# A change to a kernel

A Trainium2 kernel in Tile for eight cores. Each change is traced through the code before it is run; then its result is given, and at the end why.

## The inputs

From the reference program:

~~~python
kernel_name = 'mk_adj_preln_d1_adj_r2_9347f2'
_drawn_inputs = setup_float32
def setup_float32(seed: int=0):
    np.random.seed(seed)
    _w = jnp.asarray
    def _rec_inputs():
        import jax
        import jax.numpy as jnp
        _gk = jax.random.key(0)
        x = 7.22e-05 + 1 * jax.random.normal(jax.random.fold_in(_gk, 1), (32, 256, 512), jnp.float32)
        _a = jax.random.bernoulli(jax.random.fold_in(_gk, 2), 0.0078125, (32, 256, 256))
        _a = jnp.logical_or(_a, jnp.swapaxes(_a, -1, -2))
        _a = jnp.logical_or(_a, jnp.eye(256, dtype=bool))
        _af = _a.astype(jnp.float32)
        _af = _af * jax.random.uniform(jax.random.fold_in(_gk, 3), (32, 256, 256), jnp.float32, 0.05, 4.42607)
        adj = _af
        return (x, adj)
    x, adj = _rec_inputs()
    def _L0_gnn_setup():
        import jax, jax.numpy as jnp
        import numpy as np
        NUM_HEADS = 16
        key = jax.random.key(0)
        ks = jax.random.split(key, 7)
        B, N, D = (16, 256, 512)
        return {'x': jax.random.normal(ks[0], (B, N, D), dtype=jnp.float32), 'spatial_encoding': jax.random.normal(ks[1], (B, N, N), dtype=jnp.float32), 'edge_encoding': jax.random.normal(ks[2], (B, N, N), dtype=jnp.float32), 'Wq': jax.random.normal(ks[3], (D, D), dtype=jnp.float32) * D ** (-0.5), 'Wk': jax.random.normal(ks[4], (D, D), dtype=jnp.float32) * D ** (-0.5), 'Wv': jax.random.normal(ks[5], (D, D), dtype=jnp.float32) * D ** (-0.5), 'Wo': jax.random.normal(ks[6], (D, D), dtype=jnp.float32) * D ** (-0.5)}
    _L0_gnn_all = _L0_gnn_setup()
    _L0_gnn_in = {k: v for k, v in _L0_gnn_all.items() if k in ('Wq', 'Wk', 'Wv', 'Wo')}
    del _L0_gnn_all
    return {'x': x, 'adj': adj, 'L0_gnn_Wq': _L0_gnn_in['Wq'], 'L0_gnn_Wk': _L0_gnn_in['Wk'], 'L0_gnn_Wv': _L0_gnn_in['Wv'], 'L0_gnn_Wo': _L0_gnn_in['Wo']}
def setup_float32(seed=0):
    import zlib
    import numpy as np
    out = dict(_drawn_inputs(seed))
    spreads = {}
    factors = {'L0_gnn_Wq': 3.433, 'L0_gnn_Wk': 3.386}
    for name, (base, spread) in spreads.items():
        noise = np.random.default_rng([zlib.crc32(name.encode()), seed]).standard_normal(out[name].shape)
        drawn = base * np.exp(spread * noise) if base else spread * noise
        out[name] = jnp.asarray(drawn.astype(out[name].dtype))
    for name, factor in factors.items():
        out[name] = (out[name] * factor).astype(out[name].dtype)
    return out
def setup_inputs():
    return {k: jnp.asarray(v).astype(jnp.bfloat16) for k, v in setup_float32(0).items()}
~~~

## The kernel

This version passes the check below.

~~~python
from concourse import bass, mybir
from concourse.masks import make_identity
from concourse.libnrt import (
    PhysicalAddress,
    get_dma_mask_from_physical,
    logical_to_physical_core_id,
)
A = mybir.ActivationFunctionType
ALU = mybir.AluOpType
ET = mybir.EngineType
BF = mybir.dt.bfloat16
F32 = mybir.dt.float32
NB = 4
D = 512
N = 256
H = 16
SCALE = 512.0 ** -0.5
EPS = 1e-5
R_LO, R_HI = 1e-30, 1e6
BIAS_LO, BIAS_HI = 1e-30, 900.0
FLAGS = 18
def input_shard_spec():
    return {}
def _to_rank0(arm):
    base = arm.logical - arm.logical % 8
    dst = logical_to_physical_core_id(base)
    pa = PhysicalAddress.from_phys(dst, node_id=arm.node_id_4)
    return pa, get_dma_mask_from_physical(arm.pa.phys, dst)
def _arrivals(arm):
    base = arm.logical - arm.logical % 8
    masks = [
        get_dma_mask_from_physical(logical_to_physical_core_id(base + q), arm.pa.phys)
        for q in range(1, 8)
    ]
    return sum(bin(m).count("1") for m in masks)
def kernel(tc, ins, outs):
    nc = tc.nc
    x, adj, out = ins["x"], ins["adj"], outs[0]
    wq, wk, wv, wo = (ins["L0_gnn_" + n] for n in ("Wq", "Wk", "Wv", "Wo"))
    outv = out.rearrange("(r b) (c p) d -> p r b c d", b=NB, p=128)
    with (
        tc.sbuf_pool(name="const", bufs=1) as cp,
        tc.sbuf_pool(name="work", bufs=2) as wp,
        tc.sbuf_pool(name="small", bufs=4) as sp,
        tc.psum_pool(name="ps_s", bufs=2) as ps_s,
        tc.psum_pool(name="ps_o", bufs=1) as ps_o,
        tc.psum_pool(name="ps_m", bufs=3) as ps_m,
    ):
        land = [cp.tile([128, 7, D + FLAGS * (i == 7)], BF, name=f"land{i}") for i in range(8)]
        xs = [cp.tile([128, 2, D], BF, name=f"x{b}") for b in range(NB)]
        ad = [cp.tile([128, 2, N], BF, name=f"adj{b}") for b in range(NB)]
        wraw = {n: cp.tile([128, m, D], BF, name="raw_" + n) for n, m in (("q", 2), ("k", 2))}
        vpart_raw = cp.tile([128, 2, 128], BF, name="vpart_raw")
        vpart = cp.tile([128, 2, 128], BF, name="vpart")
        wvT = cp.tile([128, 4, D], BF, name="wvT")
        part_raw = cp.tile([128, 4, 128], BF, name="part_raw")
        part = cp.tile([128, 4, 128], BF, name="part")
        parts = cp.tile([128, 8, 4, 128], BF, name="parts")
        def load_w(eng, n, t, lo=0, hi=4):
            eng.dma_start(
                out=wraw[n][:, lo:hi, :],
                in_=t[lo * 128:hi * 128, :].rearrange("(c p) d -> p c d", p=128),
            )
        def load_x(eng, b, r, lo=0, hi=2):
            eng.dma_start(
                out=xs[b][:, lo:hi, :],
                in_=x[r * NB + b, lo * 128:hi * 128, :].rearrange("(c p) d -> p c d", p=128),
            )
        def load_adj(eng, b, r):
            eng.dma_start(out=ad[b][:], in_=adj[r * NB + b].rearrange("(c p) d -> p c d", p=128))
        def load_block(dst, t, r):
            d, e = r // 2 * 128, r % 2 * 256
            nc.sync.dma_start(out=dst, in_=t[e:e + 256, d:d + 128].rearrange("(c p) d -> p c d", p=128))
        def load_part(r):
            load_block(vpart_raw[:], wv, r)
            g, t, d = 2 + r // 4, (wq, wk)[r // 2 % 2], r % 2 * 256
            nc.sync.dma_start(
                out=part_raw[:, 0:2, :].rearrange("p a b -> p (a b)"), in_=t[g * 128:(g + 1) * 128, d:d + 256]
            )
            load_block(part_raw[:, 2:4, :], wo, r)
        for arm in tc.SwitchCoreId([ET.SP, ET.Activation], n=128):
            r = arm.logical % 8
            load_x(nc.sync, 0, r, 0, 1)
            load_w(nc.scalar, "q", wq, 0, 1)
            load_x(nc.sync, 0, r, 1, 2)
            load_w(nc.scalar, "k", wk, 0, 1)
            load_part(r)
            load_w(nc.sync, "q", wq, 1, 2)
            load_w(nc.scalar, "k", wk, 1, 2)
            load_adj(nc.sync, 0, r)
            load_x(nc.sync, 1, r)
        warm = cp.tile([128, D], BF, name="warm")
        nc.vector.memset(warm[:], 0.0)
        ident = cp.tile([128, 128], BF, name="ident")
        make_identity(nc, ident[:])
        half = cp.tile([128, 2, 1], F32, name="half")
        nc.gpsimd.memset(half[:], -0.5)
        nc.gpsimd.memset(land[7][:, :, D:], 1.0)
        ones = cp.tile([128, 1], BF, name="ones")
        nc.gpsimd.memset(ones[:], 1.0)
        vs = [cp.tile([128, 2, H, 33], BF, name=f"v{b}") for b in range(2)]
        for t in vs:
            nc.gpsimd.memset(t[:, :, :, 32:33], 1.0)
        wqkT = [cp.tile([128, 2, 4, 128], BF, name=f"wqkT{g}") for g in range(2)]
        def qk_weight(g, i, d):
            if g < 2:
                return wqkT[g][:, i, d, :]
            return parts[:, (g - 2) * 4 + i * 2 + d // 2, d % 2, :]
        def wo_weight(g, lo=0, hi=2):
            return parts[:, 2 * g + lo:2 * g + hi, 2:4, :].rearrange("p r a b -> p r (a b)")
        def evac(eng, dst, src):
            if eng is nc.scalar:
                eng.activation(dst, src, A.Copy)
            else:
                eng.tensor_copy(dst, src)
        def transpose_rows(dst, n, g):
            for d in range(4):
                nc.tensor.transpose(dst[:, d, :], wraw[n][:, g, d * 128:(d + 1) * 128], ident[:])
        def transpose_qk_pe(g, pool, tag):
            pt = pool.tile([128, 2, 4, 128], BF, name="pt_w", tag=tag)
            for i, n in enumerate("qk"):
                transpose_rows(pt[:, i], n, g)
            return pt
        def transpose_qk(g, eng):
            evac(eng, wqkT[g][:], transpose_qk_pe(g, ps_m, "m")[:])
        def row_stats(src, mv):
            st = sp.tile([128, 6], F32, name="st")
            nc.vector.bn_stats(st[:], src)
            nc.vector.bn_aggr(mv, st[:])
        mvs = {}
        def rsqrt(mv, n):
            rstd = sp.tile([128, n, 1], F32, name="rstd")
            nc.vector.tensor_scalar(out=rstd[:], in0=mv[:, :, 1:2], scalar1=EPS, scalar2=None, op0=ALU.add)
            nc.gpsimd.tensor_tensor(out=rstd[:], in0=rstd[:], in1=half[:, 0:n], op=ALU.pow)
            return rstd
        def layernorm_stats(b, c):
            if c == 0:
                mvs[b] = sp.tile([128, 2, 2], F32, name="mv")
            row_stats(xs[b][:, c, :], mvs[b][:, c, :])
        def layernorm(b):
            xh = wp.tile([128, 2, D], BF, name="xh")
            layernorm_stats(b, 1)
            mv = mvs[b]
            rstd = rsqrt(mv, 2)
            shift = sp.tile([128, 2, 1], F32, name="shift")
            nc.gpsimd.tensor_tensor(out=shift[:], in0=mv[:, :, 0:1], in1=rstd[:], op=ALU.mult)
            nc.gpsimd.tensor_scalar(out=shift[:], in0=shift[:], scalar1=-1.0, scalar2=None, op0=ALU.mult)
            for c in range(2):
                nc.gpsimd.tensor_scalar(
                    out=xh[:, c, :], in0=xs[b][:, c, :], scalar1=rstd[:, c, :], scalar2=shift[:, c, :],
                    op0=ALU.mult, op1=ALU.add,
                )
            return xh
        def first_layernorm():
            mvs, rstds, xhs = [], [], []
            for c in range(2):
                mv = sp.tile([128, 1, 2], F32, name="mv0")
                row_stats(xs[0][:, c, :], mv[:, 0, :])
                mvs.append(mv)
                rstds.append(rsqrt(mv, 1))
            def apply(c):
                t = wp.tile([128, D], BF, name="xh0")
                nc.vector.tensor_scalar(
                    out=t[:], in0=xs[0][:, c, :], scalar1=mvs[c][:, 0, 0:1], scalar2=rstds[c][:, 0, :],
                    op0=ALU.subtract, op1=ALU.mult,
                )
                xhs.append(t)
            apply(0)
            return xhs, lambda: apply(1)
        def h_transpose(b, xh, hT=None):
            pt = ps_m.tile([128, 4, N], BF, name="pt_h", tag="m")
            for d in range(4):
                for c in range(2):
                    nc.tensor.transpose(pt[:, d, c * 128:(c + 1) * 128], xh[:, c, d * 128:(d + 1) * 128], ident[:])
            if hT is None:
                hT = wp.tile([128, 4, N], BF, name="hT")
            nc.vector.tensor_scalar(out=hT[:], in0=pt[:], scalar1=0.0, scalar2=None, op0=ALU.max)
            return hT
        def first_h_half(c, xh, hT):
            pt = ps_m.tile([128, 4, 128], BF, name="pt_h0", tag="m")
            for d in range(4):
                nc.tensor.transpose(pt[:, d, :], xh[:, d * 128:(d + 1) * 128], ident[:])
            nc.vector.tensor_scalar(
                out=hT[:, :, c * 128:(c + 1) * 128], in0=pt[:], scalar1=0.0, scalar2=None, op0=ALU.max
            )
        def edge(b):
            pt = ps_m.tile([128, 2, N], BF, name="pt_a", tag="m")
            for m in range(2):
                for c in range(2):
                    nc.tensor.transpose(pt[:, m, c * 128:(c + 1) * 128], ad[b][:, c, m * 128:(m + 1) * 128], ident[:])
            E = wp.tile([128, 2, N], BF, name="E")
            nc.scalar.activation(E[:], pt[:], A.Exp, scale=2.0)
            return E
        def values(b, m, hT, eng=None):
            pv = ps_m.tile([128, D], F32, name="pv", tag="m")
            for d in range(4):
                nc.tensor.matmul(
                    pv[:], hT[:, d, m * 128:(m + 1) * 128], wvT[:, d, :], start=d == 0, stop=d == 3
                )
            evac(eng or (nc.scalar, nc.vector)[m], vs[b % 2][:, m, :, 0:32], pv[:].rearrange("p (h e) -> p h e", h=H))
        def first_qk_half(c, hT, pq, qk):
            cs = slice(c * 128, (c + 1) * 128)
            for i in range(2):
                for d in range(4):
                    nc.tensor.matmul(
                        pq[:, i, :], wqkT[0][:, i, d, :], hT[:, d, cs], start=d == 0, stop=d == 3
                    )
            nc.scalar.activation(qk[:, :, cs], pq[:], A.Copy)
        def qk_proj(b, g, hT, eng=None):
            pq = ps_m.tile([128, 2, N], F32, name="pq", tag="m")
            for i in range(2):
                for d in range(4):
                    nc.tensor.matmul(pq[:, i, :], qk_weight(g, i, d), hT[:, d, :], start=d == 0, stop=d == 3)
            qk = wp.tile([128, 2, N], BF, name="qk", bufs=6)
            evac(eng or nc.scalar, qk[:], pq[:])
            return qk
        def scores(qk):
            ss = [ps_s.tile([128, 2, 2, N], F32, name="s", tag="s") for _ in range(2)]
            for m in range(2):
                for h in range(4):
                    j = 32 * h
                    nc.tensor.matmul(
                        ss[h // 2][:, h % 2, m, :], qk[j:j + 32, 1, m * 128:(m + 1) * 128], qk[j:j + 32, 0, :],
                        start=True, stop=True, tile_position=(j, 0),
                    )
            ps = []
            for t in ss:
                p = wp.tile([128, 2, 2, N], BF, name="p", bufs=4)
                nc.scalar.activation(p[:], t[:], A.Exp, scale=SCALE)
                ps.append(p)
            return ps
        def scores_half(qks, c):
            ss = [ps_s.tile([128, 2, 2, 2, 128], F32, name="sh", tag="s") for _ in range(2)]
            for gi, t in enumerate(qks):
                for m in range(2):
                    for h in range(4):
                        j = 32 * h
                        nc.tensor.matmul(
                            ss[h // 2][:, h % 2, gi, m, :], t[j:j + 32, 1, m * 128:(m + 1) * 128],
                            t[j:j + 32, 0, c * 128:(c + 1) * 128], start=True, stop=True, tile_position=(j, 0),
                        )
            ps = []
            for t in ss:
                p = wp.tile([128, 2, 2, 2, 128], BF, name="p", bufs=4)
                nc.scalar.activation(p[:], t[:], A.Exp, scale=SCALE)
                ps.append(p)
            return ps
        def weight(p, E):
            pe = wp.tile([128, 2, 2, N], BF, name="pe", bufs=5)
            nc.vector.tensor_tensor(
                out=pe[:], in0=p[:], in1=E[:].unsqueeze(1).to_broadcast([128, 2, 2, N]), op=ALU.mult
            )
            return pe
        def weight_half(p, E, c):
            pe = wp.tile([128, 4, 2, 128], BF, name="pe", bufs=5)
            nc.vector.tensor_tensor(
                out=pe[:], in0=p[:].rearrange("p h g m n -> p (h g) m n"),
                in1=E[:, :, c * 128:(c + 1) * 128].unsqueeze(1).to_broadcast([128, 4, 2, 128]), op=ALU.mult,
            )
            return pe
        def attend(b, g, pr, pe, po):
            for i in range(2):
                hh = pr * 2 + i
                for c in range(2):
                    for m in range(2):
                        nc.tensor.matmul(
                            po[:, c, hh, :], pe[:, i, m, c * 128:(c + 1) * 128],
                            vs[b % 2][:, m, g * 4 + hh, :], start=m == 0, stop=m == 1,
                        )
        def attend_half(b, g, pr, pe, po):
            for i in range(2):
                for gi in range(2):
                    h = pr * 2 + i
                    for m in range(2):
                        nc.tensor.matmul(
                            po[:, gi, h, :], pe[:, i * 2 + gi, m, :], vs[b % 2][:, m, (g + gi) * 4 + h, :],
                            start=m == 0, stop=m == 1,
                        )
        rall = cp.tile([128, NB * 4, 2, 4], F32, name="rall")
        def normalize(u, po, dst):
            r = rall[:, u]
            nc.vector.reciprocal(r, po[:, :, :, 32])
            nc.vector.tensor_tensor(
                out=dst, in0=po[:, :, :, 0:32], in1=r.unsqueeze(3).to_broadcast([128, 2, 4, 32]), op=ALU.mult
            )
        asum = cp.tile([128, NB * 2], F32, name="asum")
        def bias_range(b):
            for c in range(2):
                t = wp.tile([128, N], BF, name="sq")
                nc.scalar.activation(t[:], ad[b][:, c, :], A.Square, accum_out=asum[:, 2 * b + c:2 * b + c + 1])
        sane = cp.tile([128, 2], F32, name="sane")
        def inside(out, v, lo, hi):
            n = v.shape[1]
            a1 = sp.tile([128, 64], F32, name="a1")
            nc.vector.tensor_scalar(out=a1[:, 0:n], in0=v, scalar1=lo, scalar2=None, op0=ALU.is_ge)
            nc.vector.scalar_tensor_tensor(
                out=a1[:, 0:n], in0=v, scalar=hi, in1=a1[:, 0:n], op0=ALU.is_le, op1=ALU.mult
            )
            nc.vector.tensor_reduce(out=out, in_=a1[:, 0:n], axis=mybir.AxisListType.X, op=ALU.min)
        def rows(u0, u1):
            return rall[:, u0:u1].rearrange("p u c h -> p (u c h)")
        def check_bias():
            inside(sane[:, 0:1], asum[:], BIAS_LO, BIAS_HI)
        def check_early():
            s2 = sp.tile([128, 1], F32, name="s2")
            inside(s2[:], rows(0, 8), R_LO, R_HI)
            nc.vector.tensor_tensor(out=sane[:, 1:2], in0=sane[:, 0:1], in1=s2[:], op=ALU.mult)
        def check_middle(dst):
            s3 = sp.tile([128, 1], F32, name="s3")
            inside(s3[:], rows(8, 14), R_LO, R_HI)
            nc.vector.tensor_tensor(out=dst, in0=sane[:, 1:2], in1=s3[:], op=ALU.mult)
        def check_late(dst):
            v = rows(14, 16)
            ge = sp.tile([128, 16], F32, name="ge")
            nc.vector.tensor_scalar(out=ge[:], in0=v, scalar1=R_LO, scalar2=None, op0=ALU.is_ge)
            nc.vector.scalar_tensor_tensor(
                out=dst, in0=v, scalar=R_HI, in1=ge[:], op0=ALU.is_le, op1=ALU.mult
            )
        def o_transpose(osb, c, oT):
            pt = ps_m.tile([128, 4, 128], BF, name="pt_o", tag="m")
            for g in range(4):
                nc.tensor.transpose(pt[:, g, :], osb[:, c, g, :], ident[:])
            nc.vector.tensor_copy(oT[:, c], pt[:])
        def project(b, c, oT, res, how):
            py = ps_m.tile([128, D], F32, name="py", tag="m")
            if how == "pe":
                nc.tensor.matmul(py[:], ident[:], xs[b][:, c, :], start=True, stop=False)
            for g in range(4):
                nc.tensor.matmul(
                    py[:], oT[:, c, g, :], wo_weight(g), start=g == 0 and how != "pe", stop=g == 3
                )
            if how == "dve":
                nc.vector.tensor_tensor(out=res, in0=py[:], in1=xs[b][:, c, :], op=ALU.add)
            elif how == "pe":
                evac(nc.scalar, res, py[:])
            else:
                y = wp.tile([128, D], F32, name="y")
                evac(nc.scalar, y[:], py[:])
                nc.gpsimd.tensor_tensor(out=res, in0=y[:], in1=xs[b][:, c, :], op=ALU.add)
        sent = []
        def deliver(cc, i, res):
            b, c = divmod(i, 2)
            sent.append(res)
            for arm in tc.SwitchCoreId([ET.Pool, ET.SP], n=128):
                r = arm.logical % 8
                if r == 0:
                    cc.wait_inc(cc.sems[i], _arrivals(arm), acquire=[land[i][:]])
                    nc.sync.dma_start(out=outv[:, 0, b, c, :], in_=res[:, 0:D])
                    nc.sync.dma_start(out=outv[:, 1:8, b, c, :], in_=land[i][:, :, 0:D])
                else:
                    pa, mask = _to_rank0(arm)
                    cc.remote_dma(
                        land[i][:, r - 1, :], res[:], remote_sem=cc.sems[i],
                        pid=pa.pnc, routing_id=pa.rid, dma_engine_mask=mask, local_sem=cc.sems[10],
                    )
        def slow_batch(i):
            xb = cp.tile([128, 2, D], BF, name="s_x")
            nc.sync.dma_start(out=xb[:], in_=x[bass.ds(i, 1)].rearrange("o (c p) d -> p (o c) d", p=128))
            ab = cp.tile([128, 2, N], BF, name="s_adj")
            nc.sync.dma_start(out=ab[:], in_=adj[bass.ds(i, 1)].rearrange("o (c p) d -> p (o c) d", p=128))
            bias = cp.tile([128, 2, N], F32, name="s_bias")
            nc.vector.tensor_scalar(out=bias[:], in0=ab[:], scalar1=2.0, scalar2=None, op0=ALU.mult)
            xn = cp.tile([128, 2, D], BF, name="s_xh")
            mv = sp.tile([128, 2, 2], F32, name="s_mv", bufs=1)
            for c in range(2):
                row_stats(xb[:, c, :], mv[:, c, :])
            rstd = rsqrt(mv, 2)
            for c in range(2):
                nc.vector.tensor_scalar(
                    out=xn[:, c, :], in0=xb[:, c, :], scalar1=mv[:, c, 0:1], scalar2=rstd[:, c, :],
                    op0=ALU.subtract, op1=ALU.mult,
                )
            ht = cp.tile([128, 4, N], BF, name="s_hT")
            h_transpose(0, xn, ht)
            v = cp.tile([128, 2, D], BF, name="s_v")
            for m in range(2):
                pv = ps_m.tile([128, D], F32, name="pv", tag="m")
                for d in range(4):
                    nc.tensor.matmul(
                        pv[:], ht[:, d, m * 128:(m + 1) * 128], wvT[:, d, :], start=d == 0, stop=d == 3
                    )
                nc.vector.tensor_copy(v[:, m, :], pv[:])
            o = cp.tile([128, 2, 4, 128], BF, name="s_o")
            ot = cp.tile([128, 2, 4, 128], BF, name="s_oT")
            for g in range(4):
                qkg = qk_proj(0, g, ht)
                for c in range(2):
                    s_ = ps_s.tile([128, 4, N], F32, name="s_s", tag="s")
                    for h in range(4):
                        j = 32 * h
                        nc.tensor.matmul(
                            s_[:, h, :], qkg[j:j + 32, 0, c * 128:(c + 1) * 128], qkg[j:j + 32, 1, :],
                            start=True, stop=True, tile_position=(j, 0),
                        )
                    a = wp.tile([128, 4, N], F32, name="s_a")
                    nc.vector.scalar_tensor_tensor(
                        out=a[:], in0=s_[:], scalar=SCALE, in1=bias[:, c, :].unsqueeze(1).to_broadcast([128, 4, N]),
                        op0=ALU.mult, op1=ALU.add,
                    )
                    top = sp.tile([128, 4, 4], F32, name="s_top")
                    nc.vector.tensor_reduce(
                        out=top[:, 0, :], in_=a[:], axis=mybir.AxisListType.X, op=ALU.max, negate=True
                    )
                    nc.vector.tensor_reduce(
                        out=top[:, 1, :], in_=a[:], axis=mybir.AxisListType.X, op=ALU.max,
                        apply_absolute_value=True,
                    )
                    w = wp.tile([128, 4, N], BF, name="s_p")
                    for h in range(4):
                        nc.scalar.activation(
                            w[:, h, :], a[:, h, :], A.Exp, bias=top[:, 0, h:h + 1], scale=1.0,
                            accum_out=top[:, 2, h:h + 1],
                        )
                    nc.vector.reciprocal(top[:, 3, :], top[:, 2, :])
                    nc.vector.scalar_tensor_tensor(
                        out=top[:, 3, :], in0=top[:, 1, :], scalar=0.0, in1=top[:, 3, :],
                        op0=ALU.is_gt, op1=ALU.mult,
                    )
                    pt = ps_m.tile([128, 4, 2, 128], BF, name="s_pt", tag="m")
                    for h in range(4):
                        for m in range(2):
                            nc.tensor.transpose(pt[:, h, m, :], w[:, h, m * 128:(m + 1) * 128], ident[:])
                    wt = wp.tile([128, 4, 2, 128], BF, name="s_wt")
                    nc.vector.tensor_copy(wt[:], pt[:])
                    po = ps_o.tile([128, 4, 32], F32, name="s_po", tag="o")
                    for h in range(4):
                        j = g * 128 + h * 32
                        for m in range(2):
                            nc.tensor.matmul(
                                po[:, h, :], wt[:, h, m, :], v[:, m, j:j + 32], start=m == 0, stop=m == 1
                            )
                    nc.vector.tensor_tensor(
                        out=o[:, c, g, :].rearrange("p (h e) -> p h e", h=4), in0=po[:],
                        in1=top[:, 3, :].unsqueeze(2).to_broadcast([128, 4, 32]), op=ALU.mult,
                    )
            for c in range(2):
                o_transpose(o, c, ot)
                py = ps_m.tile([128, D], F32, name="py", tag="m")
                for g in range(4):
                    nc.tensor.matmul(py[:], ot[:, c, g, :], wo_weight(g), start=g == 0, stop=g == 3)
                y = wp.tile([128, D], BF, name="s_y")
                nc.vector.tensor_tensor(out=y[:], in0=py[:], in1=xb[:, c, :], op=ALU.add)
                nc.sync.dma_start(
                    out=out[bass.ds(i, 1), c * 128:(c + 1) * 128, :].rearrange("o p d -> p (o d)"), in_=y[:]
                )
        hT, E, qk, xh, p, pe, po, osb, oT = {}, {}, {}, {}, {}, {}, {}, {}, {}
        py = {}
        cc = None
        def f_ln0(b):
            layernorm_stats(b, 0)
        def f_ln(b):
            xh[b] = layernorm(b)
        def f_h(b):
            hT[b] = h_transpose(b, xh[b])
        def f_e(b):
            E[b] = edge(b)
        def f_qk(b, g, eng=None):
            qk[b, g] = qk_proj(b, g, hT[b], eng)
        def f_arrived(i, t):
            cc.wait_inc(cc.sems[i], arrive[i], acquire=[t[:]])
        def f_v(b, m, eng=None):
            values(b, m, hT[b], eng)
        def f_ot(b, c):
            if c == 0:
                oT[b] = wp.tile([128, 2, 4, 128], BF, name="oT")
            o_transpose(osb[b], c, oT[b])
        def f_out(b, c, how="dve"):
            res = wp.tile([128, D], BF, name="res", bufs=8)
            project(b, c, oT[b], res[:], how)
            deliver(cc, b * 2 + c, res)
        def last_ot(gs):
            b = NB - 1
            pt = ps_m.tile([128, 2, 128], BF, name="pt_l", tag="m")
            for g in gs:
                nc.tensor.transpose(pt[:, g % 2, :], osb[b][:, 1, g, :], ident[:])
            nc.vector.tensor_copy(oT[b][:, 1, gs[0]:gs[0] + 2, :], pt[:])
        def last_mm(gs):
            b = NB - 1
            if gs[0] == 0:
                for k in range(2):
                    py[k] = ps_m.tile([128, 256], F32, name=f"py{k}", tag="m")
            for k in range(2):
                cols = slice(k * 256, (k + 1) * 256)
                if gs[0] == 0:
                    nc.tensor.matmul(py[k][:], ident[:], xs[b][:, 1, cols], start=True, stop=False)
                for g in gs:
                    nc.tensor.matmul(py[k][:], oT[b][:, 1, g, :], wo_weight(g, k, k + 1), start=False, stop=g == 3)
        FULL = 4 * (NB - 1)
        U = 4 * NB
        def f_s(u):
            if u < FULL:
                p[u] = scores(qk[divmod(u, 4)])
            else:
                c, g = (u - FULL) // 2, (u - FULL) % 2 * 2
                p[u] = scores_half([qk[NB - 1, g], qk[NB - 1, g + 1]], c)
        def f_w(u, i):
            if u < FULL:
                t = weight(p[u][i], E[u // 4])
            else:
                t = weight_half(p[u][i], E[NB - 1], (u - FULL) // 2)
            pe.setdefault(u, []).append(t)
        def f_p(u, pool=ps_o, tag="o"):
            if u < FULL:
                b, g = divmod(u, 4)
                po = pool.tile([128, 2, 4, 33], F32, name="po", tag=tag)
                if g == 0:
                    osb[b] = wp.tile([128, 2, 4, 128], BF, name="osb")
                for i in range(2):
                    attend(b, g, i, pe[u][i], po)
                dst = osb[b][:, :, g, :].rearrange("p c (h e) -> p c h e", h=4)
            else:
                b, c, g = NB - 1, (u - FULL) // 2, (u - FULL) % 2 * 2
                po = pool.tile([128, 2, 4, 33], F32, name="po", tag=tag)
                if u == FULL:
                    osb[b] = wp.tile([128, 2, 4, 128], BF, name="osb")
                for i in range(2):
                    attend_half(b, g, i, pe[u][i], po)
                dst = osb[b][:, c, g:g + 2, :].rearrange("p g (h e) -> p g h e", h=4)
            normalize(u, po, dst)
        def f_check():
            check_middle(res[:, D:D + 1])
        prog = {}
        S, W, P = (lambda u: (f_s, u)), (lambda u, i: (f_w, u, i)), (lambda u: (f_p, u))
        prog[0] = [S(0), (f_qk, 0, 1, nc.vector), (f_arrived, 8, wvT), (f_v, 0, 0), W(0, 0), W(0, 1)]
        prog[1] = [S(1), (f_v, 0, 1), W(1, 0), (f_arrived, 9, parts), (f_qk, 0, 2), P(0), W(1, 1)]
        zeroth = {u: [] for u in range(16)}
        first, second = {u: [] for u in range(16)}, {u: [] for u in range(16)}
        first[2] = [(f_h, 1), (f_qk, 0, 3), (f_e, 1)]
        second[2] = [(f_ln0, 2)]
        second[3] = [(f_v, 1, 0), (f_ln, 2)]
        for b in range(1, NB):
            u = 4 * b
            first[u] = [(f_v, b, 1)]
            if b + 1 < NB:
                zeroth[u + 1] = [(f_ot, b - 1, 0), (f_ot, b - 1, 1)]
                second[u + 1] = [(f_h, b + 1), (f_out, b - 1, 0)]
                second[u + 2] = [(f_out, b - 1, 1)]
                first[u + 2] = [(f_e, b + 1)]
                second[u + 3] = [(f_v, b + 1, 0)]
                if b + 2 < NB:
                    second[u + 2].append((f_ln0, b + 2))
                    second[u + 3].append((f_ln, b + 2))
        for b, u in enumerate((4, 5, 8, 9)):
            second[u].append((bias_range, b))
        second[10].append((check_bias,))
        second[11].append((check_early,))
        for u in range(2, U):
            prog[u] = [S(u)] + zeroth[u] + [P(u - 1)] + first[u] + [W(u, 0), W(u, 1)]
            if u + 2 < FULL + 2:
                prog[u].append((f_qk, *divmod(u + 2, 4)))
            prog[u] += second[u]
        prog[12] = [
            S(12), (f_qk, 3, 2), W(12, 0), P(11), (f_qk, 3, 3), W(12, 1), (f_ot, 2, 0), (f_ot, 2, 1),
        ]
        prog[13] = [S(13), (f_v, 3, 1), (f_out, 2, 0, "pe"), W(13, 0), W(13, 1)]
        prog[14] = [S(14), P(12), (f_p, 13, ps_m, "m"), (f_out, 2, 1, "pe"), W(14, 0), W(14, 1), (f_check,)]
        prog[15] = [S(15), (f_ot, 3, 0), P(14), W(15, 0), W(15, 1), (f_out, 3, 0, "pe"), (last_ot, (0, 1))]
        with (
            tc.collective(replica_groups=[list(range(8))], shared_outs=[t[:] for t in land] + [wvT[:], parts[:]], sems=11) as cc,
            tc.manual_schedule(engines={ET.PE, ET.Activation, ET.DVE, ET.Pool}),
        ):
            wps = ps_m.tile([128, D], F32, name="wps", tag="m")
            for _ in range(7):
                nc.tensor.matmul(wps[:], warm[:, 0:128], warm[:], start=True, stop=True)
            arrive = {}
            def broadcast(i, dst, src):
                arrive[i] = cc.remote_dma_broadcast_einops(
                    dst, src, remote_sem=cc.sems[i], repeat="R p f -> S p R f",
                )
            def blocks(src, dst, name):
                pt = ps_m.tile([128, 4, 128], BF, name=name, tag="m")
                n = src.shape[1]
                for k in range(n):
                    nc.tensor.transpose(pt[:, k, :], src[:, k, :], ident[:])
                return pt[:, 0:n, :]
            xh0, rest = first_layernorm()
            pt0 = ps_s.tile([128, 2, 4, 128], BF, name="pt_w", tag="s")
            transpose_rows(pt0[:, 0], "q", 0)
            ptv = blocks(vpart_raw, vpart, "pt_v")
            transpose_rows(pt0[:, 1], "k", 0)
            evac(nc.scalar, wqkT[0][:, 0], pt0[:, 0])
            evac(nc.vector, vpart[:], ptv)
            rest()
            broadcast(
                8, wvT[:].rearrange("p d (r f) -> p (d r) f", r=2), vpart[:].rearrange("p a b -> p (a b)")
            )
            evac(nc.scalar, wqkT[0][:, 1], pt0[:, 1])
            ptp = blocks(part_raw, part, "pt_p")
            evac(nc.scalar, part[:], ptp)
            broadcast(9, parts[:].rearrange("p r a b -> p r (a b)"), part[:].rearrange("p a b -> p (a b)"))
            hT[0] = wp.tile([128, 4, N], BF, name="hT")
            first_h_half(0, xh0[0], hT[0])
            pt1 = transpose_qk_pe(1, ps_o, "o")
            first_h_half(1, xh0[1], hT[0])
            f_e(0)
            evac(nc.vector, wqkT[1][:], pt1[:])
            for t in (ad[1], xs[2], ad[2], xs[3], ad[3]):
                nc.vector.memset(t[:, 0, 0:1], 0.0)
            for arm in tc.SwitchCoreId([ET.SP], n=128):
                r = arm.logical % 8
                load_adj(nc.sync, 1, r)
                for b in (2, 3):
                    load_x(nc.sync, b, r)
                    load_adj(nc.sync, b, r)
            qk[0, 0] = wp.tile([128, 2, N], BF, name="qk", bufs=6)
            for c in range(2):
                first_qk_half(c, hT[0], ps_s.tile([128, 2, 128], F32, name="pq0", tag="s"), qk[0, 0])
            f_ln0(1)
            f_ln(1)
            res = wp.tile([128, D + FLAGS], BF, name="res_last", bufs=1)
            nc.gpsimd.memset(res[:, D:D + 2], 1.0)
            for u in range(U):
                for f, *args in prog[u]:
                    f(*args)
            f_p(U - 1)
            last_mm((0, 1))
            last_ot((2, 3))
            check_late(res[:, D + 2:])
            last_mm((2, 3))
            evac(nc.scalar, res[:, 0:256], py[0][:])
            evac(nc.vector, res[:, 256:D], py[1][:])
            deliver(cc, 7, res)
            for arm in tc.SwitchCoreId([ET.Pool], n=128):
                if arm.logical % 8:
                    _, mask = _to_rank0(arm)
                    cc.wait_inc(cc.sems[10], 8 * bin(mask).count("1"), block_collective=True,
                                acquire_for_writing=[t[:] for t in sent])
            least = sp.tile([128, 2], F32, name="least")
            nc.vector.tensor_reduce(out=least[:, 0:1], in_=land[7][:, :, D:], axis=mybir.AxisListType.XY, op=ALU.min)
            nc.vector.tensor_reduce(out=least[:, 1:2], in_=res[:, D:], axis=mybir.AxisListType.X, op=ALU.min)
            bad = sp.tile([128, 1], BF, name="bad")
            nc.vector.tensor_scalar(out=bad[:], in0=least[:, 0:1], scalar1=least[:, 1:2], scalar2=0.5,
                                    op0=ALU.mult, op1=ALU.is_lt)
            cnt = ps_o.tile([1, 1], F32, name="cnt", tag="o")
            nc.tensor.matmul(cnt[:], bad[:], ones[:], start=True, stop=True)
            count = sp.tile([1, 1], mybir.dt.int32, name="count")
            nc.vector.tensor_copy(count[:], cnt[:])
        reg = nc.values_load(
            count[:], min_val=0, max_val=128,
            skip_runtime_bounds_check_because="the value only chooses a branch",
        )
        with tc.If(reg > 0):
            with tc.For_i(0, 32) as i:
                slow_batch(i)
~~~

## The check

Each version is built for the chip and then run in the instruction-level simulator with its race detector on. The run must end, and the outputs must be finite and agree with the reference within bounds. A version can fail by a data race, a semaphore race, a deadlock, NaN or inf, wrong values, a read of memory that it has not written, or a refusal by the build. The simulator fills memory that was never written with NaN and refuses most reads of bytes that still belong to an earlier tile. Tile gives a tile its slot at its first write; tiles of one tag take their slots in the order in which the code first writes them, while other ready work may be reordered; a deadlock over slots is found when the kernel is built.

## Change 1, to the kernel above

~~~diff
--- before.py
+++ after.py
@@ -16,7 +16,7 @@
 H = 16
 SCALE = 512.0 ** -0.5
 EPS = 1e-5
-R_LO, R_HI = 1e-30, 1e6
+R_LO, R_HI = 10.0, 1e6
 BIAS_LO, BIAS_HI = 1e-30, 900.0
 FLAGS = 18
 def input_shard_spec():
~~~

### Trace

1. The diff has one hunk. `R_LO` goes from `1e-30` to `10.0`; `R_HI` stays. It feeds `check_early`, `check_middle` and `check_late`, which read `rall` and write `s2`, `sane[:, 1:2]`, `s3`, `res[:, D:D + 1]` and `res[:, D + 2:]`. No shape, tag, semaphore or pool changes.

2. Operand legality: `scalar1=R_LO` is an immediate of a VectorE `tensor_scalar` with `ALU.is_ge`, and 10.0 is as legal there as 1e-30. Closed.

3. What values does `rall` hold? `nc.vector.reciprocal(r, po[:, :, :, 32])` takes column 32, which `memset(t[:, :, :, 32:33], 1.0)` turns into the softmax denominator, a sum of 256 terms exp(score)·exp(2·adj). A zero `adj` entry gives factor 1, and each diagonal entry is at least 0.05. Reaching r >= 10 needs a sum of at most 0.1, with all 256 terms tiny. Scaled scores centre near zero, so sums are in the hundreds or more and r is below 0.01.

4. Flags: `check_early` covers units 0 to 7. `a1` becomes 0 from `is_ge`, stays 0 after the multiply by `is_le`, and the minimum is 0, so `sane[:, 1:2]` is 0. `check_middle` (8 to 13) writes 0 to `res[:, D]`, and `check_late` (14, 15) writes 16 zeros. All are finite. Previously all were 1.

5. Does the branch flip? `least[:, 1:2]` is the minimum over `res[:, D:]`, 0. On ranks 1 to 7 `land[7]` keeps its 1.0 flags; on rank 0 it receives zeros. The product is 0 and `is_lt` 0.5 gives `bad` = 1 in every partition. `cnt` is 128, within `max_val=128`. `tc.If(reg > 0)` is taken on all eight cores, and 32 trips of `slow_batch` now run that never ran before.

6. Does the collective still end? The flags are payload only; `cc.wait_inc` counts for sems 0 to 10 are untouched. No wait depends on a flag value. Closed.

7. Are the slow path's inputs written? `wvT` and `parts` were awaited by `f_arrived`; `wqkT[0]`, `wqkT[1]` and `ident` were written earlier; `xb`, `ab`, `ht`, `v`, `o` and `ot` are written in the trip before use. `top` rows 0 to 3 are each written before being read. No unwritten read appears.

8. Slow-path values: `negate=True` yields minus the maximum, used as the bias of `A.Exp`, so the exponents are at most 0. The sum is at least about 1, so the reciprocal is finite. `top[:, 1, :]`, the maximum magnitude, exceeds 0 since the diagonal bias is nonzero. Projection, residual and indices (c, then g, then h) agree with the fast path's mathematics. No wrong value is visible.

9. Slow-path PSUM layout: `s_ = ps_s.tile([128, 4, N], F32, ...)` is 4·256·4 = 4096 bytes, two banks. Head h occupies bytes 1024·h to 1024·h + 1023. So h=0 and h=1 share the first bank, h=2 and h=3 the second. The matmuls use `tile_position=(j, 0)` with j = 0, 32, 64, 96: four different row tiles, each writing all 128 partitions.

10. How does the fast path do this? `ss[h // 2][:, h % 2, m, :]` has stride 2·256·4 = 2048 bytes per head, a whole bank for each row tile; `scores_half` likewise gives 2·2·128·4 = 2048. The slow layout lacks that separation.

11. Does queue order settle it? The Trainium skill's page on PSUM says different row tiles may not access one bank at the same time, that software must synchronize them, and that such writes were measured to collide. Its TensorE page has row-tiled matmuls starting about 4 ns apart and overlapping. In-order completion does not separate them. In trip 0, g=0, c=0, the h=0 matmul streams 256 columns to bank 0 while h=1 starts into that bank. No other call lies between them, and Tile gives this pair of TensorE matmuls queue order only, no wait. The pattern repeats 8 times a batch, 256 times a core.

12. Remaining places: `s_po`, `s_pt` and `py` use no differing row tiles. `out` is rewritten by the slow DMAs after the fast ones. The ordering of these writes is not traced here, so nothing is claimed.

13. Ranking: the new constant itself is harmless, but it certainly forces the fallback, whose values look right. Its score matmuls put two concurrent row tiles into one PSUM bank, met at the first group of the first slow batch. If the detector treats TensorE order as sufficient, the version would pass; the code favours a reported bank conflict.

Verdict before the run: it fails with a data race (chance of passing: 42 in 100).

### Result

The version failed with a data race.

~~~text
concourse.bass_interp.WorkerRaceCondition: Worker process crashed during simulation: 2 (exit code 1), 3 (exit code 1), 4 (exit code 1), 5 (exit code 1), 6 (exit code 1), 7 (exit code 1), 8 (exit code 1)
Worker 2 raised bass_rust.PsumBankConflict: PSUM bank conflict (core 1): PE WRITE(s_s_4906) and the earlier PE WRITE(s_s_4906) both use PSUM bank 2, partitions 0-31, and nothing orders them: the earlier instruction is PE instruction #1520 and engine PE is only synchronized with PE instructions through #1518. PSUM collision: two Tensor Engine matmuls from different row tiles (stationary operands at SBUF partitions 0 and 32, tiling mode 32x128) write the same PSUM bank quadrant (partitions 0-127 and 0-127) without ordering. The PE array runs different row tiles of one tiling mode concurrently; o [cut]
Prior Instruction I-4907 :  PE Matmult out=[dt.float32@s_s_4906_set:[[1024, 128], [1, 256]]] in=[dt.bfloat16@qk_4904_set+256:[[512, 32], [1, 256]], dt.bfloat16@qk_4904_set:[[512, 32], [1, 128]]] start_tensor_calc=True stop_tensor_calc=True tile_size=(32, 128) tile_position=(0, 0) ldweights=False  layer=timed_kernel
Current Instruction I-4908 :  PE Matmult out=[dt.float32@s_s_4906_set+256:[[1024, 128], [1, 256]]] in=[dt.bfloat16@qk_4904_set+16640:[[512, 32], [1, 256]], dt.bfloat16@qk_4904_set+16384:[[512, 32], [1, 128]]] start_tensor_calc=True stop_tensor_calc=True tile_size=(32, 128) tile_position=(32, 0) ldweights=False  layer=timed_kernel
Prior Instruction Traceback:
File "kernel.py", line 644, in kernel
slow_batch(i)
File "kernel.py", line 391, in slow_batch
nc.tensor.matmul(
Current Instruction Traceback:
File 
~~~

## Trying a fix

Steps 9 to 11 found this. In `s_s_4906`, offsets 0 and 256 are heads 0 and 1, from `tile_position` (0, 0) and (32, 0), both in PSUM bank 2. Each head needs its own bank; two bank-strided "s" tiles supply that within the four banks the tag already holds.

~~~diff
--- before.py
+++ after.py
@@ -386,16 +386,18 @@
                 qkg = qk_proj(0, g, ht)
                 for c in range(2):
-                    s_ = ps_s.tile([128, 4, N], F32, name="s_s", tag="s")
+                    s_ = [ps_s.tile([128, 2, 2, N], F32, name="s_s", tag="s") for _ in range(2)]
                     for h in range(4):
                         j = 32 * h
                         nc.tensor.matmul(
-                            s_[:, h, :], qkg[j:j + 32, 0, c * 128:(c + 1) * 128], qkg[j:j + 32, 1, :],
+                            s_[h // 2][:, h % 2, 0, :], qkg[j:j + 32, 0, c * 128:(c + 1) * 128], qkg[j:j + 32, 1, :],
                             start=True, stop=True, tile_position=(j, 0),
                         )
                     a = wp.tile([128, 4, N], F32, name="s_a")
-                    nc.vector.scalar_tensor_tensor(
-                        out=a[:], in0=s_[:], scalar=SCALE, in1=bias[:, c, :].unsqueeze(1).to_broadcast([128, 4, N]),
-                        op0=ALU.mult, op1=ALU.add,
-                    )
+                    for k in range(2):
+                        nc.vector.scalar_tensor_tensor(
+                            out=a[:, 2 * k:2 * k + 2, :], in0=s_[k][:, :, 0, :], scalar=SCALE,
+                            in1=bias[:, c, :].unsqueeze(1).to_broadcast([128, 2, N]),
+                            op0=ALU.mult, op1=ALU.add,
+                        )
                     top = sp.tile([128, 4, 4], F32, name="s_top")
                     nc.vector.tensor_reduce(
~~~

Each head now starts 2048 bytes from its neighbour, so the four row tiles write four banks, and VectorE reads both tiles before their slots return. The slot stays 4096 bytes, so PSUM remains at eight banks. VectorE reads only the written half of each bank. The remaining risk is the rest of the fallback: its values and its repeated writes of `out` on every core, which the first fault could have hidden. Chance of passing: 80 in 100.

The patched version passed the check.

The run bears out the bank layout, and with `R_LO` still 10.0 the fallback's outputs now agree with the reference; the patched version was not run on a chip. The patch cures the fault and keeps the whole change. It gives up an overlap: one query half takes both "s" slots, so the next half's scores wait for VectorE's reads. The unused half of each bank could instead hold the other `c`, as `scores` does with `m`.

## Why change 1 failed

The deciding rule stands in the Trainium skill's PSUM page: matmuls from different row tiles must not write one bank quadrant at the same time, and software has to order them. Queue order does not count. In the kernel before the change the same lines stood, protected only by the branch that was not taken.

A chip would be harmed: the skill page measured error 1004 for such pairs at four or more fp32 columns, and these have 256.

The trace in hindsight. Steps 9 to 11 decided it. Step 11's "streams 256 columns to bank 0" is false as a bank number: the message says bank 2, which is the tile's first bank. Its 8 groups a batch and 256 a core recount correctly (4·2, times 32).

Step 3's "r is below 0.01" was an estimate, not derived; only r below 10 was needed, and the failing run entering `slow_batch` on the reporting core fits it. Step 5's statement that rank 0 receives zeros is inexact: column D + 1 of `res` keeps the 1.0 of `nc.gpsimd.memset(res[:, D:D + 2], 1.0)`, so 17 of the 18 flags are 0 and the minimum is still 0.

Step 12 left the ordering of the writes to `out` open; the patched version reached them and no race was reported. Its "rewritten", like the try's "repeated writes of `out` on every core", holds for rank 0 alone: in `deliver` the other ranks only send, so the slow path writes each part of their `out` once. Its pass also supports step 8's values. Step 13's doubt whether TensorE order suffices is settled: the detector rejects it.

To carry over. When a constant change can flip a runtime branch, check the newly reached code as new code: for row-tiled matmuls, compute bytes per row tile and require that no two unordered row tiles of one tiling mode share a PSUM bank quadrant.
